# A change to a kernel

A Trainium2 kernel in raw Bass. Each change is traced through the code before it is run; then its result is given, and at the end why.

## The inputs

The reference program's inputs, by name, type and shape:

~~~text
x: float32 [2, 256, 64, 64]
L0_conv_w_qkv: float32 [768, 256]
L0_conv_w_proj: float32 [256, 256]
L1_conv_g_w: float32 [256, 256]
L1_conv_g_b: float32 [256]
L1_conv_theta_w: float32 [64, 64]
L1_conv_theta_b: float32 [64]
L1_conv_phi_w: float32 [64, 192]
L1_conv_phi_b: float32 [64]
L1_conv_W_w: float32 [256, 256]
L1_conv_W_b: float32 [256]
L1_conv_bn_gamma: float32 [256]
L1_conv_bn_beta: float32 [256]
L1_conv_bn_mean: float32 [256]
L1_conv_bn_var: float32 [256]
~~~

## The kernel

This version passes the check below. Parts that the changes do not touch are left out, as marked.

~~~python
from collections import namedtuple
from contextlib import ExitStack
import concourse.bass as bass
from concourse import mybir
ALU = mybir.AluOpType
ACT = mybir.ActivationFunctionType
AX = mybir.AxisListType
F32 = mybir.dt.float32
F16 = mybir.dt.float16
BF16 = mybir.dt.bfloat16
I32 = mybir.dt.int32
B, C, H, W = 2, 256, 64, 64
N = H * W
CT = C // 128
HEADS, D = 8, 32
G = 4
NG = HEADS // G
CH = 512
NC = N // CH
JT = N // 128
CM = C // 4
M = N // 4
MT = M // 128
LP = G * CH // 128
EPS = 1e-5
QS = 16.0
MW = 1024.0
MW1 = 256.0
SCORE1 = 1.0 / (QS * QS)
PS = 1024.0
WS = 256.0
YS = 1.0 / (QS * WS)
LIMIT = 60.0
SCORE = 1.0 / (QS * QS * float(D) ** 0.5)
GROUP = 3
RING = 24
SUM_D = [2, 6, 9, 13, 16, 20, 23, 27]
SUM_V = [j for j in range(JT) if j not in SUM_D]
ADDS = len(SUM_V) - 1
UNITS = NC * JT * G
GROUPS = -(-UNITS // GROUP)
def group_size(k):
    return min(GROUP, UNITS - k * GROUP)
def exps_through(c, j):
    return ((c * JT + j) * G + G - 1) // GROUP + 1
def adds_through(j):
    return max(1, sum(1 for t in SUM_V if t <= j) - 1)
def halves_by(k):
    if k == GROUPS - 1:
        return 2 * NC * JT
    halves = min(k * GROUP // 2, 2 * (min((k + 1) * GROUP, UNITS) // G))
    return halves - (halves % (2 * JT) in (1, 2 * JT - 1))
BY_DMA = [3, 4, 5, 6]
BY_PE = [c for c in range(NC) if c not in BY_DMA]
BUFFERS = range(4)
SIDES = [("g", c, k) for c in range(NC) for k in range(CT)] + [("gt", m, 0) for m in range(MT)]
SIDES.insert(16, ("turn", 0, 0))
TURNED = SIDES.index(("turn", 0, 0))
FIRST = 3
SIDES_AT = [[] for _ in range(JT)]
for _s in range(FIRST, len(SIDES)):
    SIDES_AT[(_s - FIRST) * (JT - 1) // (len(SIDES) - FIRST)].append(_s)
assert SUM_V[:2] == [0, 1] and RING % GROUP == 0 and RING % G == 0
Part = namedtuple("Part", "tensor tensor_end scalar vector vector_end gpsimd sync sems signals")
KB = 1024
def conv_seq(nc, x, wqkv, wproj, gw, tw, pw, ww, vectors, biases, out, r_dram, r1_dram):
    x_v = x.rearrange("b (t p) n -> b p t n", p=128)
    out_v = out.rearrange("b (t p) n -> b p t n", p=128)
    with ExitStack() as root:
        used = {}
        def unique(name):
            used[name] = used.get(name, 0) + 1
            return name if used[name] == 1 else f"{name}_{used[name]}"
        def sb(ctx, name, shape, dt=F32):
            return ctx.enter_context(nc.sbuf_tensor(unique(name), shape, dt))
        def sem(ctx, name):
            return ctx.enter_context(nc.semaphore(unique(name)))
        scores6 = root.enter_context(nc.psum_tensor("scores6", [128, 6 * CH], F32))
        bank = [scores6[:, i * 3 * CH:(i + 1) * 3 * CH] for i in range(2)]
        psOL = root.enter_context(nc.psum_tensor("psOL", [128, 2 * CH], F32))
        psO, psL = psOL[:, 0:CH], psOL[:, CH:2 * CH]
        def slot(i):
            return scores6[:, (i % 6) * CH:(i % 6 + 1) * CH]
# ... lines 84 to 89 left out
        ident = sb(root, "ident", [128, 128])
        ones = sb(root, "ones", [128, D])
        spread = sb(root, "spread", [64, 128])
        X = sb(root, "X", [128, CT, N])
        O = sb(root, "O", [128, CT, N])
# ... lines 95 to 97 left out
        L = sb(root, "L", [128, CH])
        Ls = sb(root, "Ls", [128, NG, NC, LP])
        bound = sb(root, "bound", [128, 4])
        arena = sb(root, "arena", [128, 32 * KB])
        def view(at, shape, dt=F32):
            size = 4 if dt == F32 else 2
            flat = arena[:, at // 4:(at + size * shape[0] * shape[1] * shape[2]) // 4]
            flat = flat if dt == F32 else flat.bitcast(dt)
            return flat.rearrange("p (a b c) -> p a b c", b=shape[1], c=shape[2])
        SECOND_AT = 48 * KB
        RING_AT = 56 * KB
        LATE = 82 * KB
        SUMS_AT = RING_AT + 2 * KB * RING
        KS = view(0, (1, G, N), F16)[:, 0]
        QS2 = [view(32 * KB + 4 * KB * k, (1, G, CH), F16)[:, 0] for k in range(2)]
        V = view(40 * KB, (1, JT, G * D))[:, 0]
# ... lines 114 to 119 left out
        P = view(RING_AT, (1, RING, CH))[:, 0]
        acc = [view(SUMS_AT + 8 * KB * k, (1, G, CH))[:, 0] for k in range(2)]
        accD = view(SUMS_AT + 16 * KB, (1, G, CH))[:, 0]
        wq32 = view(SUMS_AT, (1, CT, 3 * C))[:, 0]
        cw32 = view(SUMS_AT + 8 * KB, (1, CT, CM + CM + C))[:, 0]
        q_dram = nc.dram_tensor("q_parts", (2, 128, N), F16, kind="Internal").ap()
# ... lines 126 to 145 left out
        LOADED = 16 * (len(loads) + len(small))
        SPREAD = 2 + 16 * 2 * G
        once = [s_wq, s_wqs, s_w, s_zero, s_sp, s_id, s_hd, s_cw, s_sq0, s_bn, s_clean, s_past] + s_x
        def load_x(sp, b, c):
            cs = slice(c * CH, (c + 1) * CH)
            sp.dma_start(X[:, :, cs], x_v[b, :, :, cs]).then_inc(s_x[c], 16)
        def end_phase(sems):
            with nc.Block() as block:
                @block.gpsimd
                def _(pool):
                    for s in sems[0::5]:
                        pool.sem_clear(s)
                @block.vector
                def _(dve):
                    for s in sems[1::5]:
                        dve.sem_clear(s)
                @block.scalar
                def _(act):
                    for s in sems[2::5]:
                        act.sem_clear(s)
                @block.tensor
                def _(pe):
                    for s in sems[3::5]:
                        pe.sem_clear(s)
                @block.sync
                def _(sp):
                    for s in sems[4::5]:
                        sp.sem_clear(s)
        def keep_busy(bank, times):
            for _ in range(times):
                nc.tensor.matmul(bank, wq[0][:, 0, 0:128], wq[0][:, 0, 0:CH], start=True, stop=True)
        def sync_setup(sp):
# ... lines 178 to 188 left out
            for r in range(2 * G):
                g, h = divmod(r, G)
                sp.dma_start(spread[32 * g + h:32 * g + h + 1, h * D:(h + 1) * D], ones[0:1, :]).then_inc(s_sp, 16)
        def gpsimd_setup(pool):
            nc.gpsimd.memset(ident[:], 0.0).then_inc(s_id, 1)
            pool.wait_ge(s_id, 1)
            nc.gpsimd.affine_select(out=ident[:], in_=ident[:], compare_op=ALU.not_equal, fill=1.0,
                                    base=0, pattern=[[-1, 128]], channel_multiplier=1).then_inc(s_id, 1)
        def vector_setup(dve):
            nc.vector.memset(cw32[:, :, 0:CM], 0.0).then_inc(s_zero, 1)
            nc.vector.memset(pw_sb[:, 0, :], 0.0).then_inc(s_zero, 1)
            nc.vector.memset(ones[:], 1.0).then_inc(s_sp, 1)
            nc.vector.memset(spread[:], 0.0).then_inc(s_sp, 1)
            nc.vector.memset(heads[:], 0.0).then_inc(s_hd, 1)
# ... lines 203 to 209 left out
        def scalar_setup(act):
            act.wait_ge(s_wq, 16)
            nc.scalar.activation(wq[0][:], wq32, ACT.Copy, scale=WS).then_inc(s_wqs, 1)
        def scalar_weights(act):
            act.wait_ge(s_w, LOADED)
            nc.scalar.activation(cw[0][:], cw32, ACT.Copy, scale=WS).then_inc(s_cw, 1)
        def scalar_deviation(act):
            act.wait_ge(s_bn, 2)
            nc.scalar.activation(sA[:, :, 0], sA[:, :, 1], ACT.Sqrt).then_inc(s_sq0, 1)
        def vector_weights(dve):
            dve.wait_ge(s_w, LOADED)
            nc.vector.tensor_scalar(sA[:, :, 0], col[:, :, 5], EPS, None, ALU.add).then_inc(s_bn, 1)
            dve.wait_ge(s_bn, 1)
            nc.vector.reciprocal(sA[:, :, 1], sA[:, :, 0]).then_inc(s_bn, 1)
            dve.wait_ge(s_cw, 1)
            nc.vector.scalar_tensor_tensor(out=cw[1][:], in0=cw32, scalar=WS, in1=cw[0][:],
                                           op0=ALU.mult, op1=ALU.subtract).then_inc(s_cw, 1)
        def vector_deviation(dve):
            dve.wait_ge(s_sq0, 1)
            nc.vector.tensor_tensor(sA[:, :, 1], sA[:, :, 0], col[:, :, 2], ALU.mult).then_inc(s_bn, 1)
            nc.vector.tensor_tensor(col[:, :, 6], col[:, :, 1], col[:, :, 4], ALU.subtract).then_inc(s_bn, 1)
            dve.wait_ge(s_bn, 4)
            nc.vector.tensor_tensor(col[:, :, 7], col[:, :, 6], sA[:, :, 1], ALU.mult).then_inc(s_bn, 1)
            dve.wait_ge(s_bn, 5)
            nc.vector.tensor_tensor(sA[:, :, 2], col[:, :, 7], col[:, :, 3], ALU.add).then_inc(s_bn, 1)
            nc.vector.tensor_scalar(sA[:, :, 3], sA[:, :, 1], 1.0 / (PS * QS), None, ALU.mult).then_inc(s_bn, 1)
            dve.wait_ge(s_bn, 7)
        def projection(g):
# ... lines 238 to 247 left out
            def stacked(c):
                return 16 * (1 + 6 * G + (1 + 3 * G) * (c // 2))
            def both_units(c):
                return scores6[:, 3 * c % 6 * CH:(3 * c % 6 + 2) * CH].rearrange("p (k n) -> p k n", n=CH)
# ... lines 252 to 268 left out
                def value_unit(c):
                    if c >= 2:
                        pe.wait_ge(s_ve, c - 1)
                    for r in range(4):
                        js = slice((4 * c + r) * 128, (4 * c + r + 1) * 128)
                        for t in range(CT):
                            for n, (xp, wp) in enumerate(((Xh, 0), (Xh, 1), (Xl, 0))):
                                last = nc.tensor.matmul(
                                    slot(3 * c + 2)[:, r * 128:(r + 1) * 128], xp[:, t, js],
                                    wq[wp][:, t, 2 * C + g * 128:2 * C + (g + 1) * 128],
                                    start=(t == 0 and n == 0), stop=(t == CT - 1 and n == 2))
                    last.then_inc(s_vm, 1)
# ... lines 281 to 286 left out
            def scalar(act, loaded, room, q_free):
                def high(c):
                    cs = slice(c * CH, (c + 1) * CH)
                    if loaded:
                        act.wait_ge(s_x[c], loaded)
                    nc.scalar.activation(Xh[:, :, cs], X[:, :, cs], ACT.Copy, scale=QS).then_inc(s_xh, 1)
# ... lines 293 to 295 left out
                for c in range(NC):
                    if c + 1 < NC:
                        high(c + 1)
                    act.wait_ge(s_mm, 2 * c + 2)
                    if c == 0 and q_free:
                        act.wait_ge(*q_free)
                    if c >= 2:
# ... lines 303 to 312 left out
            def vector(dve, between):
                def largest(c):
                    dve.wait_ge(s_sq, c + 1)
                    if c >= 2:
                        dve.wait_ge(s_nx, c - 1)
                    nc.vector.tensor_tensor(most, most if c >= 2 else sq[0], sq[c % 2], ALU.max).then_inc(s_nx, 1)
                def low(c):
                    cs = slice(c * CH, (c + 1) * CH)
                    dve.wait_ge(s_xh, c + 1)
                    nc.vector.scalar_tensor_tensor(out=Xl[:, :, cs], in0=X[:, :, cs], scalar=QS, in1=Xh[:, :, cs],
                                                   op0=ALU.mult, op1=ALU.subtract).then_inc(s_xl, 1)
# ... lines 324 to 338 left out
            def sync(sp):
                for c in range(NC):
# ... lines 341 to 351 left out
                    sp.dma_start(q_dram[:, :, cs].rearrange("s p n -> p s n"), staged[c % 2][:, 0, :, :]
                                 ).then_inc(s_st[c % 2], 16)
            sems = [s_mm, s_ev, s_hi, s_xh, s_xl, s_sq, s_nx, s_vm, s_ve] + s_st
            signals = dict(ev=s_ev, ve=s_ve, nx=s_nx, st=s_st, stacked=stacked)
            return Part(tensor, None, scalar, vector, None, None, sync, sems, signals)
        def attention(g, ready_for, ahead):
            s_ev, s_ve, s_nx, s_st, stacked = (ready_for.signals[n] for n in ("ev", "ve", "nx", "st", "stacked"))
            s_dma = [sem(root, f"s_dma{k}_{g}") for k in range(2)]
            s_ready = sem(root, f"s_ready_{g}")
            s_exp = sem(root, f"s_exp_{g}")
            s_pv = sem(root, f"s_pv_{g}")
            s_add = sem(root, f"s_add_{g}")
            s_sum = sem(root, f"s_sum_{g}")
            s_o_free = sem(root, f"s_o_free_{g}")
            s_l_free = sem(root, f"s_l_free_{g}")
            s_out = sem(root, f"s_out_{g}")
            s_inv = sem(root, f"s_inv_{g}")
            s_r = sem(root, f"s_ri_{g}")
            s_b = sem(root, f"s_b_{g}")
            s_tr = sem(root, f"s_tr0_{g}")
            s_q = [sem(root, f"s_q{k}_{g}") for k in range(2)]
            guard = psL
            def both(c):
                return (psO, psL)[c % 2]
            def sums_of_acc(pe, c):
                pe.wait_ge(s_add, (c + 1) * ADDS)
                for h in range(G):
                    last = nc.tensor.matmul(both(c)[h * D:(h + 1) * D, :], ones[:], acc[c % 2][:, h, :],
                                            start=False, stop=True)
                last.then_inc(s_sum, 1)
            def sums_of_dma(pe, c):
                pe.wait_ge(s_o_free, c + 1)
                for k in range(2):
                    pe.wait_ge(s_dma[k], 16 * len(SUM_D) * (c + 1))
                for h in range(G):
                    last = nc.tensor.matmul(both(c)[h * D:(h + 1) * D, :], ones[:], accD[:, h, :],
                                            start=True, stop=False)
                last.then_inc(s_sum, 1)
            def tensor(pe, free):
                def scores(k):
                    for i in range(group_size(k)):
                        n, h = divmod(k * GROUP + i, G)
                        c, j = divmod(n, JT)
                        if h == 0 and c == 0 and j % 4 == 0:
                            pe.wait_ge(s_st[j // 4 % 2], stacked(j // 4))
                        if h == 0 and j == 0 and c == 1:
                            pe.wait_ge(s_st[1], stacked(1))
                        if h == 0 and j == 0 and c >= 2:
                            pe.wait_ge(s_q[c % 2], 48 * (c // 2))
                        for m in range(4):
                            last = nc.tensor.matmul(bank[k % 2][m * D:(m + 1) * D, i * CH:(i + 1) * CH],
                                                    KS[0:3 * D, h, j * 128 + m * D:j * 128 + (m + 1) * D],
                                                    QS2[c % 2][0:3 * D, h, :], start=True, stop=True)
                    last.then_inc(s_ready, 1)
                def values(n, lo, hi):
                    c, j = divmod(n, JT)
                    if j == 0 and lo == 0 and c >= 2:
                        pe.wait_ge(s_l_free, c - 1)
                    if j == 0 and lo == 0 and c == 1:
                        pe.wait_ge(s_b, 3)
                    r = n * G % RING
                    for h in range(G):
                        last = nc.tensor.matmul(both(c)[h * D:(h + 1) * D, lo:hi], V[:, j, h * D:(h + 1) * D],
                                                P[:, r + h, lo:hi], start=(j == 0), stop=(j == JT - 1))
                    if hi == CH:
                        last.then_inc(s_pv, 1)
                if free:
                    pe.wait_ge(*free)
# ... lines 420 to 427 left out
                for k in range(GROUPS):
                    pe.wait_ge(s_exp, k + 1)
                    if k + 2 < GROUPS:
                        scores(k + 2)
                    if k == 0:
                        pe.wait_ge(s_nx, NC)
                        nc.tensor.matmul(guard, heads[:], top, start=True, stop=True).then_inc(s_tr, 1)
                    if k == 2:
                        pe.wait_ge(s_b, 2)
                        pe.wait_ge(s_id, 2)
                        nc.tensor.transpose(guard[0:1, 0:128], bound[:, 2:3], ident[:, :]).then_inc(s_tr, 1)
                    for c in range(NC - 1):
                        if k == exps_through(c, JT - 1) + 3:
                            sums_of_dma(pe, c)
                        if k == exps_through(c, JT - 1) + 6:
                            sums_of_acc(pe, c)
                    at, end = halves_by(k - 1) if k else 0, halves_by(k)
                    while at < end:
                        n, odd = divmod(at, 2)
                        if odd or at + 1 == end:
                            values(n, odd * CH // 2, (odd + 1) * CH // 2)
                            at += 1
                        else:
                            values(n, 0, CH)
                            at += 2
            def tensor_end(pe):
                sums_of_dma(pe, NC - 1)
                sums_of_acc(pe, NC - 1)
            def slot_free(act, m):
                c, j = divmod(m, JT)
                act.wait_ge(s_pv, m + 1)
                if j in SUM_D:
                    for k in range(2):
                        act.wait_ge(s_dma[k], 16 * (c * len(SUM_D) + SUM_D.index(j) + 1))
                else:
                    act.wait_ge(s_add, c * ADDS + adds_through(j))
            def room(act):
                for m in range(NC * JT - RING // G, NC * JT - RING // G + 2):
                    slot_free(act, m)
            def scalar(act):
                for k in range(GROUPS):
                    u, size = k * GROUP, group_size(k)
                    act.wait_ge(s_ready, k + 1)
                    if u == 6:
                        act.wait_ge(s_nx, NC)
                    if u == 12:
                        for c in (NC - 2, NC - 1):
                            act.wait_ge(s_st[c % 2], stacked(c))
                    for m in range(u, u + size):
                        if m % G == 0 and m >= RING:
                            slot_free(act, (m - RING) // G)
                    nc.scalar.activation(P[:, u % RING:u % RING + size, :],
                                         bank[k % 2][:, 0:size * CH].rearrange("p (u n) -> p u n", n=CH),
                                         ACT.Exp, scale=SCORE).then_inc(s_exp, 1)
            def output_out(dve, c):
                dve.wait_ge(s_pv, (c + 1) * JT)
                nc.vector.tensor_copy(O[:, g, c * CH:(c + 1) * CH], both(c)).then_inc(s_o_free, 1)
            def sums_out(dve, c):
                dve.wait_ge(s_sum, (c + 1) * 2)
                if c:
                    dve.wait_ge(s_out, 16 * c)
                elif ahead:
                    dve.wait_ge(ahead.signals["out"], 16 * NC)
                nc.vector.tensor_copy(L[:], both(c)).then_inc(s_l_free, 1)
            def vector(dve, at, room):
                dve.wait_ge(s_tr, 1)
                nc.vector.tensor_reduce(bound[:, 0:1], guard, AX.X, ALU.max).then_inc(s_b, 1)
                dve.wait_ge(s_b, 1)
                nc.vector.tensor_tensor(bound[:, 2:3], bound[:, 0:1], bound[:, 0:1], ALU.mult).then_inc(s_b, 1)
                dve.wait_ge(s_tr, 2)
                nc.vector.tensor_reduce(worst[:, at:at + 1], guard[0:1, 0:128], AX.X, ALU.max).then_inc(s_b, 1)
                if room:
                    dve.wait_ge(*room)
                for c in range(NC):
                    for n in range(ADDS):
                        if n == 5 and c:
                            sums_out(dve, c - 1)
                        j = SUM_V[n + 1]
                        dve.wait_ge(s_exp, exps_through(c, j))
                        r = (c * JT + j) * G % RING
                        new = acc[c % 2]
                        if n == 0:
                            r0 = (c * JT + SUM_V[0]) * G % RING
                            old = P[:, r0:r0 + G, :]
                        else:
                            dve.wait_ge(s_add, c * ADDS + n)
                            old = new
                        if j == JT - 1:
                            nc.vector.tensor_tensor(new[:, 0:2, :], old[:, 0:2, :], P[:, r:r + 2, :], ALU.add)
                            output_out(dve, c)
                            nc.vector.tensor_tensor(new[:, 2:G, :], old[:, 2:G, :], P[:, r + 2:r + G, :], ALU.add
                                                    ).then_inc(s_add, 1)
                        else:
                            nc.vector.tensor_tensor(new, old, P[:, r:r + G, :], ALU.add).then_inc(s_add, 1)
                        if n == ADDS // 2 and c:
                            dve.wait_ge(s_out, 16 * c)
                            nc.vector.reciprocal(Ls[:, g, c - 1:c, :], Ls[:, g, c - 1:c, :]).then_inc(s_inv, 1)
            def vector_end(dve):
                sums_out(dve, NC - 1)
            def gpsimd(pool, clean):
                for c in range(NC):
                    if c == 2 and clean:
                        pool.wait_ge(s_out, 16)
                        clean(pool)
                    for i, j in enumerate(SUM_D):
                        for k in range(2):
                            r = (c * JT + j) * G % RING + 2 * k
                            src = P[:, r:r + 2, :].rearrange("p h n -> p (h n)")
                            dst = accD[:, 2 * k:2 * k + 2, :].rearrange("p h n -> p (h n)")
                            pool.wait_ge(s_exp, exps_through(c, j))
                            if i == 0:
                                if c:
                                    pool.wait_ge(s_sum, c * 2 - 1)
                                elif ahead:
                                    pool.wait_ge(ahead.signals["sum"], NC * 2 - 1)
                                nc.gpsimd.dma_start(dst, src).then_inc(s_dma[k], 16)
                            else:
                                pool.wait_ge(s_dma[k], 16 * (c * len(SUM_D) + i))
                                nc.gpsimd.dma_start(dst, src, accum_op=ALU.add).then_inc(s_dma[k], 16)
                for k in range(2):
                    pool.wait_ge(s_dma[k], 16 * NC * len(SUM_D))
                pool.dma_reset(range(s_dma[0].num, s_dma[1].num + 1))
            def sync(sp, b, following=None):
                for c in range(NC):
                    if c == NC - 1:
                        sp.wait_ge(s_r, 16 * (NC - 1))
                    if c == NC - 1 and following:
                        sp.wait_ge(s_ready, GROUPS)
                        following(sp)
                    sp.wait_ge(s_l_free, c + 1)
                    sp.dma_start(Ls[:, g, c:c + 1, :], L[0:128:D, :]).then_inc(s_out, 16)
                    if c + 2 < NC:
                        cs = slice((c + 2) * CH, (c + 3) * CH)
                        sp.wait_ge(s_ready, exps_through(c, JT - 1))
                        sp.wait_ge(s_st[c % 2], stacked(c + 2))
                        for r, part in enumerate((0, 1, 0)):
                            sp.dma_start(QS2[c % 2][r * D:(r + 1) * D, :, :],
                                         q_dram[part, :, cs].rearrange("(h d) n -> d h n", d=D)
                                         ).then_inc(s_q[c % 2], 16)
                    if c < NC - 1:
                        sp.wait_ge(s_inv, c + 1)
                        sp.dma_start(r_dram[b, g * G:(g + 1) * G, c * CH:(c + 1) * CH], Ls[:, g, c:c + 1, :]
                                     ).then_inc(s_r, 16)
            sems = [s_ready, s_exp, s_pv, s_add, s_sum, s_o_free, s_l_free, s_out, s_inv, s_r, s_b, s_tr] + s_dma + s_q
            signals = dict(out=s_out, sum=s_sum, ready=s_ready, exp=s_exp, l_free=s_l_free, r=s_r, room=room)
            return Part(tensor, tensor_end, scalar, vector, vector_end, gpsimd, sync, sems, signals)
        def second_layer(behind, homes):
            R1 = view(0, (1, 1, N))[:, 0, 0]
            Rr = R1[0:64, :]
            Yh = view(16 * KB, (1, CT, N), F16)[:, 0]
            Yl = view(32 * KB, (1, CT, N), F16)[:, 0]
            Ph = view(16 * KB, (2, MT, CH), F16)
            Pl = view(32 * KB, (2, MT, CH), F16)
            P32 = O[:].rearrange("p t (m n) -> p t m n", n=CH)
            junk = view(SECOND_AT, (1, 2, M))[:, 0]
            th = view(SECOND_AT + 8 * KB, (1, 2, CH))[0:CM, 0]
# ... lines 584 to 594 left out
            TA = view(LATE, (1, 1, N), F16)[:, 0, 0]
            TB = view(LATE + 8 * KB, (1, 1, N), F16)[:, 0, 0]
            PA = view(LATE + 16 * KB, (1, 1, M), F16)[:, 0, 0]
            PB = view(LATE + 18 * KB, (1, 1, M), F16)[:, 0, 0]
# ... lines 599 to 632 left out
            s_n = sem(root, "s_n")
            s_tr = sem(root, "s_tr")
            s_t = sem(root, "s_t1")
            s_row = sem(root, "s_row")
# ... lines 637 to 645 left out
            ROWS = [0, 1, NC - 1, NC]
            q = CH // 4
            SZ = [3, 3, 2]
            NE = len(SZ)
            HALF = JT // 2
            def rows_of(c):
                return 0 if c < ROWS[1] else 1 if c < ROWS[2] else 2
            def two_banks(i):
                k = (i + 1) % 3
                return scores6[:, k * 2 * CH:(k + 1) * 2 * CH]
            def spread_to(c):
                return psOL if c else scores6[:, 4 * CH:6 * CH]
            def side_bank(s):
                return (psO, psL)[s % 2]
            def gpsimd(pool, b, clean):
                if b is not None:
                    pool.wait_ge(behind.signals["sum"], NC * 2)
                nc.gpsimd.memset(TB[CM:128, :].bitcast(F32), 0.0).then_inc(s_pad, 1)
                nc.gpsimd.memset(PB[CM:128, :].bitcast(F32), 0.0).then_inc(s_pad, 1)
                pool.wait_ge(s_pad, 2)
                nc.gpsimd.memset(PB[CM:CM + 1, :], MW1).then_inc(s_pad, 1)
                for i in range(JT):
                    pool.wait_ge(s_mx, i + 1)
                    nc.gpsimd.tensor_scalar(m16[:, i:i + 1], mx[:, i:i + 1], -SCORE1, None, ALU.mult
                                            ).then_inc(s_m16, 1)
                    pool.wait_ge(s_m16, i + 1)
                    nc.gpsimd.tensor_copy(stat[:, 0, i:i + 1], m16[:, i:i + 1]).then_inc(s_mb, 1)
                if clean:
                    pool.wait_ge(s_e0, JT)
                    pool.wait_ge(s_r1, 32)
                    pool.wait_ge(s_row, 32)
                    pool.wait_ge(s_s, 1)
                    pool.wait_ge(s_t, 2)
                    clean(pool)
            def tensor(pe, b, between):
                def broadcast(c):
                    pe.wait_ge(s_rc[rows_of(c)], 16 * NG)
                    if c:
                        pe.wait_ge(s_norm, BY_PE[BY_PE.index(c) - 1] + 1)
                    if c == 1 and between:
                        pe.wait_ge(behind.signals["l_free"], NC)
                    for g in range(NG):
                        rows = slice(32 * g, 32 * g + G)
                        last = nc.tensor.matmul(spread_to(c)[:, g * CH:(g + 1) * CH], spread[rows, :],
                                                Rr[rows, c * CH:(c + 1) * CH], start=True, stop=True)
                    last.then_inc(s_bc, 1)
                def project(c, t):
                    u = CT * c + t
                    pe.wait_ge(s_norm, c + 1)
                    if u >= 4:
                        pe.wait_ge(s_ev, u - 3)
                    for k in range(CT):
                        last = nc.tensor.matmul(slot(u % 4), wp_sb[:, k, t * 128:(t + 1) * 128],
                                                O[:, k, c * CH:(c + 1) * CH], start=(k == 0), stop=(k == CT - 1))
                    last.then_inc(s_mm, 1)
                def theta_phi(c):
                    pe.wait_ge(s_yl, CT * c + CT)
                    if c >= 2:
                        pe.wait_ge(s_th, c - 1)
                        pe.wait_ge(s_pool, c - 1)
                    terms = [(w[:, t, 0:2 * CM], y[:, t, c * CH:(c + 1) * CH]) for t in range(CT)
                             for w, y in ((cw[0], Yh), (cw[1], Yh), (cw[0], Yl))]
                    for n, (w, y) in enumerate(terms):
                        last = nc.tensor.matmul(slot(4 + c % 2), w, y, start=(n == 0), stop=(n == len(terms) - 1))
                    last.then_inc(s_tp, 1)
                def side(s):
                    kind, x, k = SIDES[s]
                    if s >= 2:
                        pe.wait_ge(s_free, s - 1)
                    else:
                        pe.wait_ge(s_norm, NC)
                    if kind == "g":
# ... lines 718 to 721 left out
                        for n, (w, y) in enumerate(terms):
                            last = nc.tensor.matmul(side_bank(s), w, y, start=(n == 0), stop=(n == len(terms) - 1))
                    elif kind == "gt":
                        pe.wait_ge(s_gp, CT * x + CT)
# ... lines 726 to 735 left out
                if between:
                    pe.wait_ge(behind.signals["exp"], GROUPS)
                broadcast(0)
                if between:
# ... lines 740 to 778 left out
                def scores(c, p, k):
                    o = NE * p + k
                    for r in range(SZ[k]):
                        m = slice((3 * k + r) * 128, (3 * k + r + 1) * 128)
                        dst = bank[o % 2][:, r * CH:(r + 1) * CH]
                        nc.tensor.matmul(dst, PA[:, m], TA[:, bass.ds(c * CH, CH)], start=True, stop=False)
                        last = nc.tensor.matmul(dst, PB[:, m], TB[:, bass.ds(c * CH, CH)],
                                                start=False, stop=True)
                    last.then_inc(s_s, 1)
                def output(c, p, t):
                    pe.wait_ge(s_yf, c * 2 + t + 1)
                    ts = slice(t * 128, (t + 1) * 128)
                    n = 0
                    for k in range(NE):
                        pe.wait_ge(s_l, (c + 2) * NE + k + 1)
                        for m in range(3 * k, 3 * k + SZ[k]):
                            for w, v in ((GTh, Ph), (GTl, Ph), (GTh, Pl)):
                                last = nc.tensor.matmul(psOL[:, t * CH:(t + 1) * CH], w[:, m, ts],
                                                        v[:, p, m, :], start=(n == 0), stop=(n == 3 * MT - 1))
                                n += 1
                    last.then_inc(s_y, 1)
                def step(c, p, go_on):
                    for k in range(NE):
                        if go_on:
                            pe.wait_ge(s_e, c * NE + k + 2)
                            scores(c + 1, 1 - p, k)
                        if k >= 1:
                            output(c, p, k - 1)
                pe.wait_ge(s_free, len(SIDES))
                keep_busy(psL, 9)
                pe.wait_ge(s_row, 16)
                for k in range(2):
                    pe.wait_ge(s_e0, JT - 1 + k)
                    scores(0, 0, k)
                pe.wait_ge(s_free, len(SIDES))
                pe.wait_ge(s_mb, JT)
                nc.tensor.transpose(psL[0:HALF, 0:128], stat[:, 0, HALF:JT], ident[:, :]).then_inc(s_tr, 1)
                pe.wait_ge(s_n, 1)
                nc.tensor.transpose(psO[0:JT, 0:128], stat[:, 1, :], ident[:, :]).then_inc(s_tr, 1)
                pe.wait_ge(s_e, 1)
                scores(0, 0, 2)
# ... lines 820 to 827 left out
                def high(u):
                    c, t = divmod(u, CT)
                    act.wait_ge(s_ev, u + 1)
                    nc.scalar.activation(Yh[:, t, c * CH:(c + 1) * CH], X[:, t, c * CH:(c + 1) * CH],
                                         ACT.Copy, scale=QS).then_inc(s_yh, 1)
                def theta(c):
                    act.wait_ge(s_tp, c + 1)
                    if c >= 2:
                        act.wait_ge(s_lo, c - 1)
                    nc.scalar.activation(th[:, c % 2, :], slot(4 + c % 2)[0:CM, :], ACT.Identity,
                                         bias=tb_sb[:, 0:1], scale=YS).then_inc(s_th, 1)
                def theta_high(c):
                    act.wait_ge(s_th, c + 1)
                    for rows in (TA, TB):
                        nc.scalar.activation(rows[0:CM, c * CH:(c + 1) * CH], th[:, c % 2, :], ACT.Copy,
                                             scale=QS).then_inc(s_hi, 1)
                def phi_high(k):
                    ks = slice(k * M // 2, (k + 1) * M // 2)
                    act.wait_ge(s_ph, (k + 1) * NC // 2)
                    for rows in (slice(0, CM), slice(CM, 128)):
                        nc.scalar.activation(PA[rows, ks], ph[:, ks], ACT.Copy, scale=QS).then_inc(s_pa, 1)
# ... lines 849 to 863 left out
                def exp_of(i):
                    act.wait_ge(s_mb, i + 1)
                    if i >= 2:
                        act.wait_ge(s_e0, i - 1)
                    nc.scalar.activation(junk[:, i % 2, :], two_banks(i), ACT.Exp, bias=stat[:, 0, i:i + 1],
                                         scale=SCORE1, accum_out=l1[:, i:i + 1]).then_inc(s_e0, 1)
# ... lines 870 to 897 left out
            def results(dve, c):
                ns = bass.ds(c * CH, CH)
                for t in range(CT):
                    dve.wait_ge(s_y, c * 2 + t + 5)
                    nc.vector.scalar_tensor_tensor(
                        out=z[:, t, :], in0=psOL[:, t * CH:(t + 1) * CH], scalar=sA[:, t, 3:4],
                        in1=R1[:, ns], op0=ALU.mult, op1=ALU.mult).then_inc(s_yf, 1)
                    dve.wait_ge(s_yf, c * 2 + t + 3)
                    dve.wait_ge(s_st, c * 32 + 16 * (t + 1))
                    nc.vector.scalar_tensor_tensor(
                        out=res[:, t, :], in0=z[:, t, :], scalar=sA[:, t, 2:3],
                        in1=X[:, t, ns], op0=ALU.add, op1=ALU.add).then_inc(s_res, 1)
            def vector(dve, b, between):
                def normalise(c):
                    cs = slice(c * CH, (c + 1) * CH)
                    if c in BY_PE:
                        dve.wait_ge(s_bc, BY_PE.index(c) + 1)
                        inverse = spread_to(c).rearrange("p (g n) -> p g n", n=CH)
                    else:
                        turn, k = divmod(BY_DMA.index(c), len(BUFFERS))
                        dve.wait_ge(s_rb[k], 16 * NG * (turn + 1))
                        inverse = Rb[k]
                    nc.vector.tensor_tensor(O[:, :, cs], O[:, :, cs], inverse, ALU.mult).then_inc(s_norm, 1)
                def residual(u):
                    c, t = divmod(u, CT)
                    cs = slice(c * CH, (c + 1) * CH)
                    dve.wait_ge(s_mm, u + 1)
                    nc.vector.tensor_tensor(X[:, t, cs], X[:, t, cs], slot(u % 4), ALU.add).then_inc(s_ev, 1)
                def low(u):
                    c, t = divmod(u, CT)
                    cs = slice(c * CH, (c + 1) * CH)
                    dve.wait_ge(s_yh, u + 1)
                    nc.vector.scalar_tensor_tensor(out=Yl[:, t, cs], in0=X[:, t, cs], scalar=QS,
                                                   in1=Yh[:, t, cs], op0=ALU.mult, op1=ALU.subtract
                                                   ).then_inc(s_yl, 1)
                def largest(dst, src):
                    return nc.vector.tensor_reduce(
                        dst.rearrange("p (a b) -> p a b", b=W // 2),
                        src.rearrange("p (a u b v) -> p a b u v", u=2, v=2, b=W // 2), AX.XY, ALU.max)
                def phi_pool(c):
                    dve.wait_ge(s_tp, c + 1)
                    largest(keys[:, c % 2, :], slot(4 + c % 2)[CM:128, :]).then_inc(s_pool, 1)
                def phi(c):
                    dve.wait_ge(s_pool, c + 1)
                    nc.vector.tensor_scalar(ph[:, c * q:(c + 1) * q], keys[:, c % 2, :], YS, tb_sb[:, 1:2],
                                            ALU.mult, ALU.add).then_inc(s_ph, 1)
                def phi_low(k):
                    ks = slice(k * M // 2, (k + 1) * M // 2)
                    dve.wait_ge(s_pa, 2 * k + 1)
                    nc.vector.scalar_tensor_tensor(out=PB[0:CM, ks], in0=ph[:, ks], scalar=QS, in1=PA[0:CM, ks],
                                                   op0=ALU.mult, op1=ALU.subtract).then_inc(s_pb, 1)
                def theta_low(c):
                    cs = slice(c * CH, (c + 1) * CH)
                    dve.wait_ge(s_hi, 2 * c + 1)
                    nc.vector.scalar_tensor_tensor(out=TA[CM:128, cs], in0=th[:, c % 2, :], scalar=QS,
                                                   in1=TA[0:CM, cs], op0=ALU.mult, op1=ALU.subtract
                                                   ).then_inc(s_lo, 1)
# ... lines 955 to 968 left out
                def values_of(s):
                    kind, x, k = SIDES[s]
                    if kind == "g":
                        dve.wait_ge(s_free, s + 1)
                        nc.vector.tensor_scalar(Gp[:, k, x * q:(x + 1) * q], pooled[:, s % 2, :], YS,
                                                col[:, k, 0:1], ALU.mult, ALU.add).then_inc(s_gp, 1)
                dve.sem_inc(s_l, 2 * NE)
                dve.sem_inc(s_y, 4)
# ... lines 977 to 981 left out
                for c in range(NC + 1):
                    if c == 1:
                        for n in range(NG):
                            dve.wait_ge(homes[n], 16 * NC if b is not None else 16)
                        nc.vector.reciprocal(Ls[:, :, NC - 1, :], Ls[:, :, NC - 1, :]).then_inc(s_rec, 1)
                    if c >= 2:
# ... lines 988 to 1022 left out
                nc.vector.reciprocal(stat[:, 1, :], l1[:]).then_inc(s_n, 1)
                dve.wait_ge(s_tr, 1)
                nc.vector.tensor_copy(m16T[:, 1, :], psL[0:HALF, 0:128]).then_inc(s_t, 1)
                dve.wait_ge(s_tr, 2)
                nc.vector.tensor_copy(sumT[:], psO[0:JT, 0:128]).then_inc(s_t, 1)
                def lows(c, p):
                    for k in range(NE):
                        ms = slice(3 * k, 3 * k + SZ[k])
                        dve.wait_ge(s_h, c * NE + k + 1)
                        nc.vector.scalar_tensor_tensor(
                            out=Pl[:, p, ms, :], in0=P32[:, p, ms, :], scalar=PS, in1=Ph[:, p, ms, :],
                            op0=ALU.mult, op1=ALU.subtract).then_inc(s_l, 1)
# ... lines 1035 to 1045 left out
            def vector_end(dve):
                results(dve, NC - 1)
            def spread_rows(sp, dram, n):
                c, k = BY_DMA[n], n % len(BUFFERS)
                cs = slice(c * CH, (c + 1) * CH)
                for g in range(NG):
                    sp.dma_start(Rb[k][:, g, :], r_dram[dram, g * G:(g + 1) * G, cs].unsqueeze(1)
                                 .broadcast_to([G, D, CH])).then_inc(s_rb[k], 16)
            def sync(sp, b, dram, following):
                def rows(k):
                    cs = slice(ROWS[k] * CH, ROWS[k + 1] * CH)
                    for g in range(NG):
                        sp.dma_start(Rr[32 * g:32 * g + G, cs], r_dram[dram, g * G:(g + 1) * G, cs]).then_inc(s_rc[k], 16)
                if b is not None:
                    sp.wait_ge(behind.signals["l_free"], NC)
                for n in BUFFERS:
                    spread_rows(sp, dram, n)
# ... lines 1063 to 1067 left out
                for n in range(len(BUFFERS), len(BY_DMA)):
                    sp.wait_ge(s_norm, BY_DMA[n - len(BUFFERS)] + 1)
                    spread_rows(sp, dram, n)
                sp.dma_start(ww_sb, ww.rearrange("(t p) o -> p t o", p=128)).then_inc(s_ww, 16)
# ... lines 1072 to 1088 left out
            def rows_ahead(sp, dram):
                for k in range(2):
                    cs = slice(ROWS[k] * CH, ROWS[k + 1] * CH)
                    for g in range(NG):
                        sp.dma_start(Rr[32 * g:32 * g + G, cs], r_dram[dram, g * G:(g + 1) * G, cs]).then_inc(s_rc[k], 16)
# ... lines 1094 to 1104 left out
        def clean_first(pool):
            for s in first_sems:
                pool.sem_clear(s)
            pool.sem_inc(s_clean, 1)
        def clean_second(pool):
            for s in layer1.sems:
                pool.sem_clear(s)
            pool.sem_inc(s_clean, 1)
        CLEAN = 2
# ... lines 1114 to 1171 left out
            def _(pool):
                gpsimd_setup(pool)
                for b in range(B):
                    attend[0].gpsimd(pool, clean_second if b else None)
                    attend[1].gpsimd(pool, None)
                    layer1.gpsimd(pool, b, clean_first if b + 1 < B else None)
# ... lines 1178 to 1193 left out
        def general(b):
            with ExitStack():
                for g in range(NG):
                    with nc.Block() as block:
                        @block.tensor
                        def _(pe):
                            project[g].tensor(pe, None)
                        @block.scalar
                        def _(act):
                            project[g].scalar(act, 16 if g == 0 else None, None, None)
                        @block.vector
                        def _(dve):
                            project[g].vector(dve, None)
                        @block.sync
                        def _(sp):
                            if g == 0:
                                for c in range(NC):
                                    load_x(sp, b, c)
                            project[g].sync(sp)
                            for c in (NC - 2, NC - 1):
                                sp.wait_ge(project[g].signals["st"][c % 2], project[g].signals["stacked"](c))
                    end_phase(project[g].sems + s_x)
                    with ExitStack() as c2:
# ... lines 1217 to 1236 left out
                                def _(pool):
                                    pool.sem_inc(s_m, 1)
# ... lines 1239 to 1269 left out
                                def _(act):
                                    act.wait_ge(s_t, 2)
                                    nc.scalar.mul(mrow[:, :], psL[0:JT, 0:128], -1.0 / MW).then_inc(s_t, 1)
                                @block.sync
                                def _(sp):
                                    for r, part in enumerate((0, 1, 0)):
                                        sp.dma_start(Qst[r * D:(r + 1) * D, :], q_dram[part, rows, :]).then_inc(s_st, 16)
                                    sp.dma_start(Kst[0:3 * D, :], KS[0:3 * D, h, :]).then_inc(s_st, 16)
                                    sp.wait_ge(s_set, 2)
                                    sp.dma_start(r_dram[b, g * G + h, :].rearrange("(p n) -> p n", p=128), one
                                                 ).then_inc(s_st, 16)
                                    sp.wait_ge(s_t, 3)
                                    sp.dma_start(Qst[96:97, :], mrow[:, :]).then_inc(s_st, 16)
                                    sp.wait_ge(s_st, 16 * 6)
# ... lines 1284 to 1286 left out
                                def _(pool):
                                    pool.sem_inc(s_t, 2)
                                    pool.sem_inc(s_p, 2)
# ... lines 1290 to 1306 left out
                                def _(act):
                                    with act.Fori(0, NC) as c:
                                        for j in range(JT):
                                            act.wait_ge(s_s, c * JT + j + 1)
                                            act.wait_ge(s_t, c * JT + j + 1)
                                            nc.scalar.activation(Pg[:, j % 2, :], scores6[:, (j % 2) * CH:(j % 2 + 1) * CH],
                                                                 ACT.Exp, scale=SCORE).then_inc(s_p, 1)
                                @block.vector
                                def _(dve):
                                    dve.sem_inc(s_o, 1)
                                    with dve.Fori(0, NC) as c:
                                        dve.wait_ge(s_t, (c + 1) * JT + 2)
                                        nc.vector.reciprocal(rec[rows, :], psL[rows, :]).then_inc(s_rec, 1)
                                        dve.wait_ge(s_rec, c + 1)
                                        nc.vector.tensor_tensor(O[rows, g, bass.ds(c * CH, CH)], psO[rows, :], rec[rows, :],
                                                                ALU.mult).then_inc(s_o, 1)
                                    dve.wait_ge(s_o, NC + 1)
                            end_phase([s_s, s_t, s_p, s_o, s_rec])
                with nc.Block() as block:
                    @block.tensor
                    def _(pe):
                        layer1.tensor(pe, None, None)
                    @block.scalar
                    def _(act):
                        layer1.scalar(act, None)
                    @block.vector
                    def _(dve):
                        layer1.vector(dve, None, None)
                        layer1.vector_end(dve)
                    @block.gpsimd
                    def _(pool):
                        layer1.gpsimd(pool, None, None)
                    @block.sync
                    def _(sp):
                        layer1.signals["rows"](sp, b)
                        for n in range(NG):
                            sp.dma_start(Ls[:, n, NC - 1, :], L[0:128:D, :]).then_inc(attend[n].signals["out"], 16)
                        layer1.sync(sp, None, b, None)
                end_phase(layer1.sems + [a.signals["out"] for a in attend])
# ... lines 1346 to 1349 left out
def kernel(**inputs):
# ... lines 1351 to 1354 left out
    def stacked(*names):
        return _np.stack([_np.asarray(inputs[f"L1_conv_{name}"]) for name in names], axis=1)
# ... lines 1357 to 1362 left out
    for name, a in zip(("x", "w_qkv", "w_proj", "g_w", "theta_w", "phi_w", "W_w", "vectors", "biases"), laid_out):
        a = _np.ascontiguousarray(a)
        arrays[f"in_{name}"] = a
        args.append(nc.dram_tensor(f"in_{name}", a.shape, _mybir.dt.from_np(a.dtype), kind="ExternalInput").ap())
    args.append(nc.dram_tensor("out", (B, C, N), _mybir.dt.float32, kind="ExternalOutput").ap())
    args.append(nc.dram_tensor("att_inv", (B, HEADS, N), _mybir.dt.float32, kind="Internal").ap())
    args.append(nc.dram_tensor("pool_inv", (B, 1, N), _mybir.dt.float32, kind="Internal").ap())
# ... lines 1370 to 1373 left out
~~~

## The check

Each version is built for the chip and then run in the instruction-level simulator with its race detector on. The run must end, and the outputs must be finite and agree with the reference within bounds. A version can fail by a data race, a semaphore race, a deadlock, NaN or inf, wrong values, a read of memory that it has not written, or a refusal by the build. The simulator fills memory that was never written with NaN and refuses most reads of bytes that still belong to an earlier tile.

## Change 1, to the kernel above

~~~diff
--- before.py
+++ after.py
@@ -34,7 +34,7 @@
 SCORE = 1.0 / (QS * QS * float(D) ** 0.5)
 GROUP = 3
 RING = 24
-SUM_D = [2, 6, 9, 13, 16, 20, 23, 27]
+SUM_D = [4, 7, 10, 13, 16, 19, 22, 25, 28]
 SUM_V = [j for j in range(JT) if j not in SUM_D]
 ADDS = len(SUM_V) - 1
 UNITS = NC * JT * G
@@ -362,6 +362,7 @@
             s_pv = sem(root, f"s_pv_{g}")
             s_add = sem(root, f"s_add_{g}")
             s_sum = sem(root, f"s_sum_{g}")
+            s_merged = sem(root, f"s_merged_{g}")
             s_o_free = sem(root, f"s_o_free_{g}")
             s_l_free = sem(root, f"s_l_free_{g}")
             s_out = sem(root, f"s_out_{g}")
@@ -373,6 +374,13 @@
             guard = psL
             def both(c):
                 return (psO, psL)[c % 2]
+            def sums(pe, c):
+                pe.wait_ge(s_o_free, c + 1)
+                pe.wait_ge(s_merged, c + 1)
+                for h in range(G):
+                    last = nc.tensor.matmul(both(c)[h * D:(h + 1) * D, :], ones[:], acc[c % 2][:, h, :],
+                                            start=True, stop=True)
+                last.then_inc(s_sum, 1)
             def sums_of_acc(pe, c):
                 pe.wait_ge(s_add, (c + 1) * ADDS)
                 for h in range(G):
@@ -437,10 +445,8 @@
                         pe.wait_ge(s_id, 2)
                         nc.tensor.transpose(guard[0:1, 0:128], bound[:, 2:3], ident[:, :]).then_inc(s_tr, 1)
                     for c in range(NC - 1):
-                        if k == exps_through(c, JT - 1) + 3:
-                            sums_of_dma(pe, c)
-                        if k == exps_through(c, JT - 1) + 6:
-                            sums_of_acc(pe, c)
+                        if k == exps_through(c, JT - 1) + 11:
+                            sums(pe, c)
                     at, end = halves_by(k - 1) if k else 0, halves_by(k)
                     while at < end:
                         n, odd = divmod(at, 2)
@@ -482,8 +488,13 @@
             def output_out(dve, c):
                 dve.wait_ge(s_pv, (c + 1) * JT)
                 nc.vector.tensor_copy(O[:, g, c * CH:(c + 1) * CH], both(c)).then_inc(s_o_free, 1)
+            def merge(dve, c):
+                for k in range(2):
+                    dve.wait_ge(s_dma[k], 16 * len(SUM_D) * (c + 1))
+                dve.wait_ge(s_add, (c + 1) * ADDS)
+                nc.vector.tensor_tensor(acc[c % 2], acc[c % 2], accD, ALU.add).then_inc(s_merged, 1)
             def sums_out(dve, c):
-                dve.wait_ge(s_sum, (c + 1) * 2)
+                dve.wait_ge(s_sum, NC + 1 if c == NC - 1 else c + 1)
                 if c:
                     dve.wait_ge(s_out, 16 * c)
                 elif ahead:
@@ -500,7 +511,9 @@
                     dve.wait_ge(*room)
                 for c in range(NC):
                     for n in range(ADDS):
-                        if n == 5 and c:
+                        if n == 3 and c:
+                            merge(dve, c - 1)
+                        if n == 8 and c:
                             sums_out(dve, c - 1)
                         j = SUM_V[n + 1]
                         dve.wait_ge(s_exp, exps_through(c, j))
@@ -519,7 +532,7 @@
                                                     ).then_inc(s_add, 1)
                         else:
                             nc.vector.tensor_tensor(new, old, P[:, r:r + G, :], ALU.add).then_inc(s_add, 1)
-                        if n == ADDS // 2 and c:
+                        if n == 14 and c:
                             dve.wait_ge(s_out, 16 * c)
                             nc.vector.reciprocal(Ls[:, g, c - 1:c, :], Ls[:, g, c - 1:c, :]).then_inc(s_inv, 1)
             def vector_end(dve):
@@ -537,9 +550,9 @@
                             pool.wait_ge(s_exp, exps_through(c, j))
                             if i == 0:
                                 if c:
-                                    pool.wait_ge(s_sum, c * 2 - 1)
+                                    pool.wait_ge(s_merged, c)
                                 elif ahead:
-                                    pool.wait_ge(ahead.signals["sum"], NC * 2 - 1)
+                                    pool.wait_ge(ahead.signals["sum"], NC)
                                 nc.gpsimd.dma_start(dst, src).then_inc(s_dma[k], 16)
                             else:
                                 pool.wait_ge(s_dma[k], 16 * (c * len(SUM_D) + i))
@@ -568,7 +581,7 @@
                         sp.wait_ge(s_inv, c + 1)
                         sp.dma_start(r_dram[b, g * G:(g + 1) * G, c * CH:(c + 1) * CH], Ls[:, g, c:c + 1, :]
                                      ).then_inc(s_r, 16)
-            sems = [s_ready, s_exp, s_pv, s_add, s_sum, s_o_free, s_l_free, s_out, s_inv, s_r, s_b, s_tr] + s_dma + s_q
+            sems = [s_ready, s_exp, s_pv, s_add, s_sum, s_merged, s_o_free, s_l_free, s_out, s_inv, s_r, s_b, s_tr] + s_dma + s_q
             signals = dict(out=s_out, sum=s_sum, ready=s_ready, exp=s_exp, l_free=s_l_free, r=s_r, room=room)
             return Part(tensor, tensor_end, scalar, vector, vector_end, gpsimd, sync, sems, signals)
         def second_layer(behind, homes):
@@ -659,7 +672,7 @@
                 return (psO, psL)[s % 2]
             def gpsimd(pool, b, clean):
                 if b is not None:
-                    pool.wait_ge(behind.signals["sum"], NC * 2)
+                    pool.wait_ge(behind.signals["sum"], NC + 1)
                 nc.gpsimd.memset(TB[CM:128, :].bitcast(F32), 0.0).then_inc(s_pad, 1)
                 nc.gpsimd.memset(PB[CM:128, :].bitcast(F32), 0.0).then_inc(s_pad, 1)
                 pool.wait_ge(s_pad, 2)
~~~

### Trace

1. Hunks, in order.
 - `SUM_D` becomes `[4, 7, 10, 13, 16, 19, 22, 25, 28]`, 9 entries; `SUM_V` then has 23 and `ADDS` is 22.
 - Semaphore `s_merged` is added, one per attention.
 - PE `sums(pe, c)` reads `acc[c % 2]` and writes `both(c)` (psO or psL).
 - The tensor loop calls `sums` at `exps_through(c, JT - 1) + 11`, in place of the calls at +3 and +6.
 - DVE `merge` adds `accD` into `acc[c % 2]`; `sums_out` waits on new `s_sum` counts.
 - `merge` goes at n == 3, `sums_out` at n == 8, the reciprocal at n == 14.
 - Pool waits on `s_merged` (c) or the earlier attention's `sum` >= NC.
 - `sems` gains `s_merged`; the second layer's Pool waits for `sum` >= NC + 1.

2. Constants. `SUM_V` is 0,1,2,3,5,6,8,9,11,12,14,15,17,18,20,21,23,24,26,27,29,30,31. The assert on `SUM_V[:2] == [0, 1]` holds. The last add, n = 21, has j = 31, so the branch `if j == JT - 1` still runs and `output_out` with it. All of n = 3, 8, 14 are below 22. `adds_through(26)` counts 19 members less one, 18; add n = 17 takes j = 26 and leaves 18. These agree.

3. Count of `s_sum`. PE does `sums` for c = 0..6, giving 7, then `tensor_end` adds 2, giving 9 = NC + 1. The call for c = 6 falls at k = (895 // 3 + 1) + 11 = 310, below GROUPS = 342, so it exists. `sums_out(c)` waits for c + 1 up to c = 6, and 9 for c = 7. The next attention's first write of `accD` waits for 8, which is reached by `sums_of_dma(7)`, the last reader of `accD`. The second layer waits for 9. Every printed wait can be met, and none is met early.

4. Can the Pool overwrite `accD` before the merge reads it? For chunk c, `pool.wait_ge(s_merged, c)` precedes the first DMA at j = 4. `s_merged` reaches c when the merge of chunk c - 1 completes. In the other direction, the merge waits on both `s_dma[k]` for 144(c + 1). No DMA of the next chunk can contribute to that count, because it is behind the merge; the full multiple of 16 means landed data, as the Trainium skill's DMA page says. Both directions are ordered.

5. Is `acc` complete when merged? The final add is split: `new[:, 0:2, :]` has no increment, and `new[:, 2:G, :]` increments `s_add`. `merge` has `dve.wait_ge(s_add, (c + 1) * ADDS)`. The later half's completion covers the earlier half, since the Trainium skill's TensorE page calls VectorE strict FIFO and its VectorE page says the next operation waits for the pipe to empty; between the halves stands `output_out` as well. The stale-read hazard that page warns of concerns a read with no semaphore, and here a wait stands before the merge.

6. Does PE read `acc` after the merge and before reuse? `sums` waits `s_merged` >= c + 1. Chunk c + 2 rewrites `acc[c % 2]` at n = 0, and DVE has already passed `sums_out(c)` at n = 8 of chunk c + 1, which waits for `s_sum` >= c + 1. For c = 6 that happens within chunk 7. The reuse is closed.

7. PSUM. `sums` writes `both(c)` with start=True after `s_o_free` >= c + 1, so `output_out` has read the values. The four outputs lie at partitions h * 32, one quadrant each; `first_mm` clears that bank and quadrant only, and nothing accumulates there afterwards. Values of chunk c + 1 use the other bank. Values of chunk c + 2 wait `s_l_free` >= c + 1, i.e. after `sums_out(c)`. For chunk 2 they start at k = 87, long after k = 54. No two engines meet in a bank.

8. Deadlock, c = 0. `exps_through(0, 31)` = 43, so PE blocks at k = 54, having `s_exp` >= 55. The merge comes after adds n = 0, 1, 2 of chunk 1 (j = 1, 2, 3), which need exps 48: present. `output_out(0)` needs `s_pv` >= 32; `halves_by(53)` = 79 halves, 39 values: present. Chunk 0's DMAs need only its exps. So the merge does not need PE beyond k = 53.
 Did exp index 54 itself need the DVE past its merge? Units 162..164 reach n = 41, so `slot_free(35)`: c = 1, j = 3, `s_add` >= 25, given by n = 2.
 DVE at n = 8 waits for `s_sum` >= 1, given at k = 54; its earlier add n = 7 (j = 9) needs `exps_through(1, 9)` = 57. That exp needs scores issued by PE at k = 54 (`scores(56)`) and before, and these precede `sums` there. No cycle.

9. Middle and last. c = 1: k = 97; exp index 97 covers units 291..293, so `slot_free(67)`, c = 2, j = 3, again before the merge. c = 6: k = 310, units 930..932, n = 233, `slot_free(227)`, c = 7, j = 3. The same holds. The Pool's chain at j = 4 waits only for the merge, which waits on neither PE `sums` nor chunk c + 1's DMAs, so the exp of j = 10 gets its slot.

10. Sync chain. `sums_out(0)` at n = 8 raises `s_l_free`; sync stores L, loads QS2 for chunk 2, then waits `s_inv`. The reciprocal at n = 14 waits `s_out` >= 16c, issued before that. PE needs the load at scores group 85, issued at k = 83; DVE's n = 14 needs exps 72. The order is feasible.

11. Does the move of the last DMA to j = 28 expose the ring's tail? n = 252 sits in units 0..3. `room` covers n = 250 and 251, now both through `s_add`, correctly for those slots. `scalar` waits for projection buffers first at u == 6, which suggests that units 0..3 hold none of them. The reuse of units 0..3 by the next attention depends on where `tensor_end` falls; it waits for every DMA through `sums_of_dma`. That call, and the writes near line 303, are left out.

12. Legality and clearing. `merge` is an fp32 add of two SBUF operands starting at partition 0, with exact in-place overlap as in the existing adds: same quadrant, one shape. `s_merged` is in `sems`; its last waiters (value 7) precede the end of the attention. The construction of `first_sems` is left out. `s_dma` stays an adjacent pair for `dma_reset`; its maximum is 1152.

13. Weighing: no fault is met on the printed lines. The riskiest new access is the Pool's fresh DMA into `accD` against the merge's read, closed by `pool.wait_ge(s_merged, c)`. Residual risk lies in the unseen lines around the ring's tail and any unseen use of the `sum` signal. The forecast is a pass.

Verdict before the run: it passes the check (chance of passing: 85 in 100).

### Result

The version failed with a data race.

~~~text
RaceCondition: Single-core race (core 0)
WRITE(arena) without proper synchronization with prior op READ(arena) that updates s_dma0_0 to 1152, but this WRITE only waited on s_dma0_0 >= 1136. The prior op is SDMA packets on SWDGE queue 0 (qPoolDynamic) engines 0,1,2,3,4,5,6,7,8,9,10,11,12,13,14,15 (#142 on engine 0).
Prior Instruction I-37945 :  PL DMACopy wait:S[s_dma0_0]>=1136 out=[dt.float32@arena_set+30720:[[32768, 128], [1, 1024]]] in=[dt.float32@arena_set+14336:[[32768, 128], [1, 1024]]] queue=qPoolDynamic mode=Copy oob_is_err=True cce_op=AluOpType.add single_packet=False ant_dge_precooked=False  update:S[s_dma0_0]+=16
Current Instruction I-34545 : DVE TensorScalarPtr wait:S[s_xh_1]>=1 out=[dt.float16@arena_set+28672:[[65536, 128], [4096, 2], [1, 512]]] in=[dt.float32@X_set:[[8192, 128], [4096, 2], [1, 512]], 16, dt.float16@arena_set+45056:[[65536, 128], [4096, 2], [1, 512]]] op0=AluOpType.mult reverse0=False op1=AluOpType.subtract reverse1=False apply_transpose=False is_tensor_scalar_addr=False is_scalar_tensor_tensor=True is_tensor_tensor_scan=False negate_second_output=False  update:S[s_xl_1]++1
~~~

## Trying a fix

The earlier operation is the Pool's last accumulate on `s_dma[0]` of attention 0: 72 DMAs times 16 is 1152. It reads `P` at float offset 14336, byte 57344, which is `RING_AT`. Chunk 7, j = 28 gives n = 252 and ring unit 0. The later write is `low(0)` of projection 1, putting `Xl` at fp16 offset 28672, the same byte. Its known count, 1136, matches `slot_free(249)`, j = 25. The line `SUM_D = [4, 7, ..., 28]` set this off: before, n = 252 was read by DVE adds, ordered by DVE itself, and the last DMA used n = 251, which `room` covers. One repair is to make `low(0)` follow that DMA. Extending `room` keeps the new schedule; it likely runs before `high(0)`, for which `low(0)` waits.

~~~diff
--- before.py
+++ after.py
@@ -469,5 +469,5 @@
                     act.wait_ge(s_add, c * ADDS + adds_through(j))
             def room(act):
-                for m in range(NC * JT - RING // G, NC * JT - RING // G + 2):
+                for m in range(NC * JT - RING // G, NC * JT - RING // G + 3):
                     slot_free(act, m)
             def scalar(act):
~~~

`room` now also calls `slot_free(252)`: `s_pv` >= 253 and both `s_dma[k]` >= 1152. Both come from the attention's own loops, whose Pool chain needs only exps and `s_merged` >= 7, so no new cycle is seen. `s_xh` carries the order to the write of `Xl`. The main risks are the left-out call site of `room` and a later fault hidden by this one. A pass is likely. Chance of passing: 87 in 100.

The patched version passed the check.

The run confirms that `room` reaching `slot_free(252)` closes the reported race; the patched version was not run on a chip. The patch cures the fault. It also makes the first `high` wait for that DMA, though `Xh` lies elsewhere. Where `room` is called was a guess at left-out lines. The Pool chain needs more than exps and `s_merged`: it also waits on its own `s_dma` counts and, in some calls, on `ahead.signals["sum"]` and on `pool.wait_ge(s_out, 16)`. Ending `SUM_D` at 27 would be another repair, since `slot_free(251)` would then wait for the last DMA; it was not run.

## Why change 1 failed

The rule, from the Trainium skill's DMA page, is that of the counts on a DMA's semaphore only the full completion count shows that it is over; a lower count on the same semaphore does not by itself order the last DMA. Before the change, among the things that protected the ring's tail were the DVE's own waits on `s_add`, for its adds that read the slots of n = 252 and 253, and `room` for the slots of n = 250 and 251, the last DMA's among them. On a chip the DMA could therefore read `Xl` bytes as softmax terms; not run there.

The trace in hindsight. Step 11 had the place and let it go. It noted that `room` covers n = 250 and 251, "now both through `s_add`, correctly for those slots", but did not ask which wait still covered the last DMA. With 27 the old `room` waited for 16 * (56 + 8) = 1024, the final count; with 28 it waits for no DMA.

It also inferred from `if u == 6` that units 0 to 3 hold no projection buffer. That test and the one at `u == 12` govern when exps may overwrite, and their counters `s_nx` and `s_st` say nothing of when the next projection writes `Xl`. The line that places `Xl` is left out; the message shows that it starts at ring unit 0. `tensor_end` waits for every DMA on PE, which orders nothing for `low(0)`, a DVE write that waits on nothing that PE signals after those waits.

Step 8 has two slips: `exps_through(1, 9)` is 167 // 3 + 1 = 56, not 57, and add n = 7 takes `SUM_V[8]`, which is j = 11, not 9. That add needs `exps_through(1, 11)` = 175 // 3 + 1 = 59, so `scores(58)`, issued at k = 56, after `sums` at k = 54 and not before it. `sums` waits only for `s_o_free` and for the merge at n == 3, not for that add, so the conclusion that there is no cycle stands, and the patched version's run reported no deadlock.

Step 13 named the ring's tail as a risk but still forecast a pass, and that forecast was wrong.

To carry over. When a ring slot's reader moves from an engine to a DMA, find the next writer of those bytes, in the following phase too, and check that some wait on its path reaches that DMA's last count. A guard such as `room`, written for fixed indices, must be recomputed when the list it tests changes.
